# A change to a kernel

A Trainium2 kernel in raw Bass. Each change is traced through the code before it is run; then its result is given, and at the end why.

## The inputs

The reference program's inputs, by name, type and shape:

~~~text
r_dense_x: float32 [1024, 13]
r_discrete_x: int32 [1024, 26]
L0_rec_lin_emb: float32 [26, 100000, 1]
L0_rec_emb_W: float32 [26, 100000, 16]
L0_rec_dense_W: float32 [13, 1]
L0_rec_dense_b: float32 [1]
L0_rec_W1: float32 [429, 1024]
L0_rec_b1: float32 [1024]
L0_rec_bn1_g: float32 [1024]
L0_rec_bn1_b: float32 [1024]
L0_rec_W2: float32 [1024, 512]
L0_rec_b2: float32 [512]
L0_rec_bn2_g: float32 [512]
L0_rec_bn2_b: float32 [512]
L0_rec_W3: float32 [512, 256]
L0_rec_b3: float32 [256]
L0_rec_bn3_g: float32 [256]
L0_rec_bn3_b: float32 [256]
L0_rec_Wout: float32 [256, 1]
L0_rec_bout: float32 [1]
L0_rec_dense_proj: float32 [13, 16]
L0_rec_cin_W0: float32 [128, 39, 39]
L0_rec_cin_W1: float32 [128, 128, 39]
L0_rec_cin_W2: float32 [128, 128, 39]
L0_rec_cin_out_W: float32 [384, 1]
L0_rec_cin_out_b: float32 [1]
~~~

## The kernel

This version passes the check below. Parts that the changes do not touch are left out, as marked.

~~~python
import concourse.bass as bass
from concourse import mybir
from contextlib import ExitStack
import math
P = 128
B = 1024
NS = 26
ND = 13
N = NS + ND
D = 16
V = 100000
F = 128
NT = B // P
NPAIR = NT // 2
DG = 4
NG = D // DG
CW = DG * P
NCH = 2 * NG
ROT = 21
RPT = 3
KT = ROT // RPT
KR = RPT * N
KQ = 2 * N
SLOT = N + 1
XR = 2 * SLOT + 1
EW = SLOT * D
DIN = NS * D + ND
H1, H2, H3 = 1024, 512, 256
K0, K1, K2, K3 = 4, H1 // P, H2 // P, H3 // P
KLAST = DIN - (K0 - 1) * P
PW = 2 * P
ROWS = [K1, K1, K1, K2, K2, K2, K3, K3, K3, K3]
AT = [sum(ROWS[:i]) for i in range(len(ROWS) + 1)]
NPRM = AT[-1]
WO = AT[9]
RSQ = 1.0 / math.sqrt(1.0 + 1e-5)
LA = 4
RING = 7
assert RING > LA and (NCH * KT) % RING == 0
NW = 96
PLAN = {(c, 2): ("xt", c + 2) for c in range(NCH)} | {(c, 5): ("x3", c + 2) for c in range(NCH)}
PLAN |= {(c, 3): ("dn", (c + 2) // NG) for c in (NG - 2, 2 * NG - 2)}
PLAN |= {(3, 0): ("out", 1, 0), (3, 3): ("out", 1, 1), (3, 4): ("out", 1, 2), (3, 6): ("out", 1, 3),
         (4, 0): ("out", 1, 4), (4, 3): ("out", 1, 5), (4, 4): ("out", 1, 6), (4, 6): ("out", 1, 7),
         (5, 6): ("out", 2, 0), (6, 0): ("out", 2, 1), (6, 4): ("out", 2, 2), (6, 6): ("out", 2, 3),
         (7, 4): ("out", 3, 0), (7, 6): ("out", 3, 1)}
SPLITS = {(4, 2): (1, 0, K1 // 2), (5, 2): (1, K1 // 2, K1 // 2), (7, 1): (2, 0, K2)}
SW = N + ROT - 2
TB = 11
SELW = (KT + 1) * KR
def build(nc, dense_x, discrete_x, lin_emb, emb_W, dense_W, dense_b, W1, b1, g1, be1, W2, b2, g2, be2,
          W3, b3, g3, be3, Wout, bout, dense_proj, cin_W0, cin_W1, cin_W2, cin_out_W, cin_out_b,
          consts, out):
    fp32 = mybir.dt.float32
    fr = mybir.dt.float32r
    i32 = mybir.dt.int32
    ALU = mybir.AluOpType
    ACT = mybir.ActivationFunctionType
    AX = mybir.AxisListType
    emb_rows = emb_W.rearrange("f v d -> (f v) d")
    lin_rows = lin_emb.rearrange("f v d -> (f v) d")
    with ExitStack() as ctx:
        def sb(name, shape, dt=fp32):
            return ctx.enter_context(nc.sbuf_tensor(name, shape, dt))
        def pb(name, shape, dt=fp32):
            return ctx.enter_context(nc.psum_tensor(name, shape, dt))
        def sem(name):
            return ctx.enter_context(nc.semaphore(name))
        ident = sb("ident", [P, P])
        identr = sb("identr", [P, P], fr)
        cst = sb("cst", [XR, SELW])
        sel = sb("sel", [XR, KT + 1, KR], fr)
        ones = sb("ones", [P, 1])
        cinw = sb("cinw", [P, 3])
        prm = sb("prm", [P, NPRM])
        scale = sb("scale", [P, K1 + K2 + K3])
        shift = sb("shift", [P, K1 + K2 + K3])
        scalars = sb("scalars", [P, 3])
        bias = sb("bias", [P, 1])
        proj = sb("proj", [P, ND, D])
        dW = sb("dW", [P, ND])
        w2col = sb("w2col", [P, NW])
        Vx = sb("Vx", [P, NW])
        AH = sb("AH", [KR, KT, P], fr)
        AL = sb("AL", [KR, KT, P], fr)
        BH = sb("BH", [KR, KT, P], fr)
        BL = sb("BL", [KR, KT, P], fr)
        W1H = sb("W1H", [P, K0, H1], fr)
        W2H = sb("W2H", [P, K1, H2], fr)
        W3H = sb("W3H", [P, K2, H3], fr)
        with ExitStack() as early:
            d1raw, d2raw, d3raw = [early.enter_context(nc.sbuf_tensor(name, shape, fp32)) for name, shape in (
# ... lines 93 to 102 left out
        L = sb("L", [P, 2, NS])
        lin = sb("lin", [P, NPAIR, 2, NS])
        dlin = sb("dlin", [P, NT, ND])
        E = [sb(f"E{p}", [P, EW]) for p in range(2)]
        EE = [sb(f"EE{p}", [P, D, XR], fr) for p in range(2)]
        XT = [sb(f"XT{p}", [XR, CW], fr) for p in range(2)]
        X3 = [sb(f"X3{p}", [KR, CW]) for p in range(2)]
        Q = [sb(f"Q{s}", [KR, CW]) for s in range(4)]
        A0 = sb("A0", [P, K0, P])
        lsum = sb("lsum", [P, NT])
        dsum = sb("dsum", [P, NT])
        base = sb("base", [P, NT])
        res = sb("res", [P, NT])
        with ExitStack() as early:
            def eb(name, shape, dt=fp32):
                return early.enter_context(nc.sbuf_tensor(name, shape, dt))
            prm_rows = eb("prm_rows", [NPRM, P])
            byrow = eb("byrow", [P, N * (SW + 1)])
            bycol = eb("bycol", [P, N * (SW + 1)])
            rotw = eb("rotw", [P, ROT, N])
            w0raw = eb("w0raw", [P, N * N])
        QH = [sb(f"QH{s}", [KR, CW], fr) for s in range(RING)]
        QL = [sb(f"QL{s}", [KR, CW], fr) for s in range(RING)]
        with ExitStack() as early:
            raw = eb("raw", [P, 2 * F * N])
        w2raw, w1raw = raw[:, 0:F * N], raw[:, F * N:2 * F * N]
        x1 = sb("x1", [P, CW])
        A1 = sb("A1", [P, K1, PW])
# ... lines 131 to 136 left out
        psS = [pb(f"psS{s}", [P, 512]) for s in range(2)]
        psR = [pb(f"psR{s}", [P, 512]) for s in range(2)]
        psA = [pb(f"psA{s}", [P, 512]) for s in range(2)]
        psB = [pb(f"psB{s}", [P, 512]) for s in range(2)]
        idx_in = sem("idx_in")
        w2_in = sem("w2_in")
# ... lines 143 to 146 left out
        id_in = sem("id_in")
# ... lines 148 to 168 left out
        rotw_done = sem("rotw_done")
# ... lines 170 to 178 left out
        st_full = sem("st_full")
        st_free = sem("st_free")
        rot_full = sem("rot_full")
        mul_done = sem("mul_done")
# ... lines 183 to 190 left out
        in_l = sem("in_l")
        act_h = sem("act_h")
        act_l = sem("act_l")
        fin_ps = sem("fin_ps")
        fin_sb = sem("fin_sb")
        block = ctx.enter_context(nc.Block())
        jobs = [("xt", 0), ("dn", 0), ("x3", 0), ("xt", 1), ("x3", 1)]
        before = len(jobs)
        jobs += [PLAN[c, k] for c in range(NCH) for k in range(KT) if (c, k) in PLAN]
        job = {name: n for n, name in enumerate(jobs)}
        STP = len(jobs) - before
        last_jobs = [x for x in jobs if x[0] == "out" or x[1] < (NCH if x[0] != "dn" else 2)]
        last_job = {name: n for n, name in enumerate(last_jobs)}
        assert STP % 2 == 0
        assert all(job[kind, n + m] - STP <= job[kind, n]
                   for kind, n, m in (("xt", 0, NCH), ("xt", 1, NCH), ("x3", 0, NCH), ("x3", 1, NCH), ("dn", 0, 2)))
        def number(i, name):
            return (last_job if isinstance(i, int) and i == NPAIR - 1 else job)[name]
        def emptied(i, *name):
            return STP * i + number(i, name) + 1
        @block.sync
        def _(sp):
            sp.dma_start(idx[:, :, :], discrete_x.rearrange("(p t) f -> p t f", t=NT)).then_inc(idx_in, 16)
            sp.dma_start(w2raw, cin_W2.rearrange("g f m -> g (f m)")).then_inc(w2_in, 16)
            sp.dma_start(w0raw[:, :], cin_W0.rearrange("f m n -> f (m n)")).then_inc(w0_in, 16)
            sp.dma_start(ident[:, :], consts[:, SELW:SELW + P]).then_inc(id_in, 16)
            sp.dma_start(w1raw, cin_W1.rearrange("f c n -> f (c n)")).then_inc(w1_in, 16)
            sp.dma_start(cst[:, :], consts[0:XR, 0:SELW]).then_inc(cst_in, 16)
            sp.dma_start(dns[:, :, :], dense_x.rearrange("(p t) f -> p t f", t=NT)).then_inc(small_in, 16)
            sp.dma_start(proj[:, :, :].rearrange("p j d -> p (j d)"),
                         dense_proj.rearrange("j d -> (j d)").partition_broadcast(P)).then_inc(small_in, 16)
            sp.dma_start(d1raw[:, 0:K0 - 1, :],
                         W1[0:(K0 - 1) * P, :].rearrange("(k p) n -> p k n", p=P)).then_inc(d1_in, 16)
            sp.dma_start(d1raw[0:KLAST, K0 - 1, :], W1[(K0 - 1) * P:DIN, :]).then_inc(d1_in, 16)
            sp.dma_start(d2raw[:, :, :], W2.rearrange("(k p) n -> p k n", p=P)).then_inc(d2_in, 16)
            sp.dma_start(d3raw[:, :, :], W3.rearrange("(k p) n -> p k n", p=P)).then_inc(d3_in, 16)
            sp.dma_start(dW[:, :], dense_W.rearrange("j o -> (j o)").partition_broadcast(P)).then_inc(small_in, 16)
            for j, src in enumerate((dense_b, bout, cin_out_b)):
                sp.dma_start(scalars[:, j:j + 1], src.partition_broadcast(P)).then_inc(small_in, 16)
            sp.wait_ge(fin_sb, 1)
            sp.dma_start(out.rearrange("(p t) o -> p (t o)", t=NT), res[:, :]).then_inc(out_st, 16)
            sp.wait_ge(out_st, 16)
        @block.gpsimd
        def _(pool):
            def gather(dst, idx_col, rows, f, done):
                pool.indirect_dma_start(dst, None, rows, bass.IndirectOffsetOnAxis(ap=idx_col, axis=0),
                                        element_offset=f * V * rows.shape[1]).then_inc(done, 16)
            def gather_lin(dst):
                for p in range(2):
                    for f in range(NS):
                        gather(dst[:, p, f:f + 1], idx_lin[:, p, f:f + 1], lin_rows, f, lin_in)
            def gather_emb_next(i, copied):
                for p in range(2):
                    pool.wait_ge(emb_in[p], 16 * NS * i + 16 * NS)
                nc.gpsimd.tensor_copy(idx_emb[:, :, :], idx[:, bass.ds(2 * i + 2, 2), :]).then_inc(pool_step, 1)
                pool.wait_ge(pool_step, copied)
                for p in range(2):
                    pool.wait_ge(lo_done, 2 * i + p + 1)
                    pool.wait_ge(st_free, emptied(i, "dn", p))
                    pool.sem_inc(pool_go, 1)
                    for f in range(NS):
                        gather(E[p][:, f * D:(f + 1) * D], idx_emb[:, p, f:f + 1], emb_rows, f, emb_in[p])
            pool.wait_ge(idx_in, 16)
            nc.gpsimd.tensor_copy(idx_emb[:, :, :], idx[:, 0:2, :]).then_inc(pool_step, 1)
            nc.gpsimd.tensor_copy(idx_lin[:, :, :], idx[:, 0:2, :]).then_inc(pool_step, 1)
            pool.wait_ge(pool_step, 2)
            for p in range(2):
                for f in range(NS):
                    gather(E[p][:, f * D:(f + 1) * D], idx_emb[:, p, f:f + 1], emb_rows, f, emb_in[p])
            sub = nc.gpsimd.tensor_tensor
            pool.wait_ge(wh_done, 1)
            sub(W1L[:, 0:K0 - 1, :], d1raw[:, 0:K0 - 1, :], W1H[:, 0:K0 - 1, :].bitcast(fp32),
                ALU.subtract)
            sub(W1L[0:KLAST, K0 - 1, :], d1raw[0:KLAST, K0 - 1, :],
                W1H[0:KLAST, K0 - 1, :].bitcast(fp32), ALU.subtract).then_inc(wl_done, 1)
            pool.wait_ge(wh_done, 2)
            sub(W2L[:, :, :], d2raw[:, :, :], W2H[:, :, :].bitcast(fp32), ALU.subtract).then_inc(wl_done, 1)
            pool.wait_ge(wh_done, 3)
            sub(W3L[:, :, :], d3raw[:, :, :], W3H[:, :, :].bitcast(fp32), ALU.subtract).then_inc(wl_done, 1)
            gather_emb_next(0, 3)
            gather_lin(L)
            with pool.Fori(1, NPAIR - 1) as i:
                gather_emb_next(i, 3 * i + 1)
                pool.wait_ge(lin_in, 2 * 16 * NS * i)
                nc.gpsimd.tensor_copy(lin[:, bass.ds(i - 1, 1), :, :].rearrange("p a t f -> p (a t) f"),
                                      L[:, :, :]).then_inc(pool_step, 1)
                nc.gpsimd.tensor_copy(idx_lin[:, :, :], idx[:, bass.ds(2 * i, 2), :]).then_inc(pool_step, 1)
                pool.wait_ge(pool_step, 3 * i + 3)
                pool.sem_inc(pool_go, 1)
                gather_lin(L)
            pool.wait_ge(lin_in, 2 * 16 * NS * (NPAIR - 1))
            nc.gpsimd.tensor_copy(lin[:, NPAIR - 2, :, :], L[:, :, :]).then_inc(lin_done, 1)
            nc.gpsimd.tensor_copy(idx_lin[:, :, :], idx[:, 2 * NPAIR - 2:2 * NPAIR, :]).then_inc(pool_step, 1)
            pool.wait_ge(pool_step, 3 * (NPAIR - 1) + 1)
            gather_lin(lin[:, NPAIR - 1, :, :])
        def rt_bank(r):
            which, k = divmod(r, KT)
            ring = ([psR[0], psR[1], psS[0]], [psA[0], psB[0], psA[1], psB[1]])[which]
            return ring[k % len(ring)], r - len(ring) if k >= len(ring) else None
        @block.tensor
        def _(pe):
            mm = nc.tensor.matmul
            def rotations(which, tiles):
                pe.wait_ge(rotw_done, which + 1)
                for k in tiles:
                    r = which * KT + k
                    bank, before = rt_bank(r)
                    if before is not None:
                        pe.wait_ge(rt_lo, before + 1)
                    nc.tensor.transpose(bank[0:KR, 0:P],
                                        rotw[:, RPT * k:RPT * k + RPT, :].rearrange("c r i -> c (r i)"),
                                        ident[:, :]).then_inc(rt_ps, 1)
            pe.wait_ge(w2_col, 1)
            pe.wait_ge(w2_in, 16)
            w2v = w2raw.rearrange("g (f m) -> g m f", m=N)
            for m in range(N):
                last = mm(psS[1][:, m:m + NW], w2v[:, m, :], w2col[:, :], start=True, stop=True)
            last.then_inc(v_ps, 1)
            pe.wait_ge(id_in, 16)
            rotations(0, range(KT))
            pe.wait_ge(v_sb, 1)
            pe.wait_ge(w1_in, 16)
            w1v = w1raw.rearrange("f (c n) -> f n c", n=N)
            tb = [psA[0], psB[0], psA[1], psB[1]]
            for n in range(N):
                j = n % TB * SLOT
                last = mm(tb[n // TB][:, j:j + NW], w1v[:, n, :], Vx[:, :], start=True, stop=True)
                if (n + 1) % TB == 0 or n + 1 == N:
                    last.then_inc(t_ps, 1)
            pe.wait_ge(prm_in, 16 * len(ROWS))
            pe.wait_ge(rt_lo, KT)
            nc.tensor.transpose(psS[0][:, 0:NPRM], prm_rows[:, :], ident[0:NPRM, 0:NPRM]).then_inc(prm_ps, 1)
            def stage_bank(i, *name):
                n = number(i, name)
                if n >= 2:
                    pe.wait_ge(st_free, STP * i + n - 1)
                return psS[n % 2]
            def x_transpose(i, c):
                p, g = c // NG % 2, c % NG
                if g == 0:
                    pe.wait_ge(lo_done, 2 * i + c // NG + 1)
                ps = stage_bank(i, "xt", c)
                for d in range(DG):
                    last = mm(ps[0:XR, d * P:(d + 1) * P], EE[p][:, g * DG + d, :], identr[:, :],
                              start=True, stop=True)
                last.then_inc(st_full, 1)
            def dnn_transpose(i, t):
                ps = stage_bank(i, "dn", t)
                for k in range(K0):
                    last = nc.tensor.transpose(ps[:, k * P:(k + 1) * P], E[t % 2][:, k * P:(k + 1) * P], ident[:, :])
                last.then_inc(st_full, 1)
            def x_copies(i, c):
                pe.wait_ge(st_free, emptied(i, "xt", c))
                ps = stage_bank(i, "x3", c)
                mm(ps[0:KR, :], sel[:, KT, :], XT[c % 2][:, :], start=True, stop=True).then_inc(st_full, 1)
            def rotate(i, c, k):
                r = KT * c + k
                if k == 0:
                    pe.wait_ge(st_free, emptied(i, "xt", c))
                if r >= 2:
                    pe.wait_ge(mul_done, KT * NCH * i + r - 1)
                mm(psR[r % 2][0:KR, :], sel[:, k, :], XT[c % 2][:, :], start=True, stop=True).then_inc(rot_full, 1)
            def products(i, c, k):
                pe.wait_ge(ql_done, KT * (NCH * i + c) + k + 1)
                ka = KQ if k == KT - 1 else KR
                q = (KT * c + k) % RING
                h, l = QH[q][:, :], QL[q][:, :]
                first, lastk = k == 0, k == KT - 1
                mm(psA[c % 2][:, :], AH[0:ka, k, :], h[0:ka, :], start=first, stop=False)
                mm(psA[c % 2][:, :], AH[0:ka, k, :], l[0:ka, :], start=False, stop=False)
                mm(psA[c % 2][:, :], AL[0:ka, k, :], h[0:ka, :], start=False, stop=lastk)
                mm(psB[c % 2][:, :], BH[:, k, :], h, start=first, stop=False)
                mm(psB[c % 2][:, :], BH[:, k, :], l, start=False, stop=False)
                last = mm(psB[c % 2][:, :], BL[:, k, :], h, start=False, stop=lastk)
                if lastk:
                    last.then_inc(acc_done, 1)
            def outputs(i, n, m):
                kk = (K0, K1, K2)[n - 1]
                wh, wl, xh, xl = {1: (W1H, W1L, A0H, A0L), 2: (W2H, W2L, A1H, A1L), 3: (W3H, W3L, A2H, A2L)}[n]
                if m == 0:
                    pe.wait_ge(wl_done, n)
                    if n == 1:
                        pe.wait_ge(in_l, 2 * i + 2)
                    else:
                        pe.wait_ge(act_l, 3 * i + n)
                ps = stage_bank(i, "out", n, m)
                for k in range(kk):
# ... lines 378 to 381 left out
                    last = mm(ps[:, 0:PW], v, xh[0:rows, k, :], start=False, stop=k == kk - 1)
                last.then_inc(st_full, 1)
            pe.wait_ge(sel_done, 2)
            pe.wait_ge(prm_sb, 1)
            x_transpose(0, 0)
            dnn_transpose(0, 0)
            rotations(1, range(4))
            x_copies(0, 0)
            rotate(0, 0, 0)
            rotate(0, 0, 1)
            rotations(1, range(4, KT))
            x_transpose(0, 1)
            rotate(0, 0, 2)
            x_copies(0, 1)
            for k in range(3, LA):
                rotate(0, 0, k)
            pe.wait_ge(rt_lo, 2 * KT)
            run = {"xt": x_transpose, "dn": dnn_transpose, "x3": x_copies, "out": outputs}
            def pair(i, final):
                for c in range(NCH):
                    for k in range(KT):
                        ahead = KT * c + k + LA
                        if not (final and ahead >= KT * NCH):
                            rotate(i, *divmod(ahead, KT))
                        products(i, c, k)
                        what, *which = PLAN.get((c, k), (None,))
                        if what == "out" or what and not (final and c + 2 >= NCH):
                            run[what](i, *which)
                        if final and c + 1 == NCH and KT - LA <= k < KT - 1:
                            if k == KT - LA:
                                pe.wait_ge(mul_done, KT * NT * NG)
                            for t in (2 * (k - KT + LA), 2 * (k - KT + LA) + 1):
                                logits(psR[0], t).then_inc(fin_ps, 1)
            def logits(bank, t):
                for k in range(K3):
                    mm(bank[:, t:t + 1], A3[:, k, t // 2, t % 2 * P:(t % 2 + 1) * P],
                       prm[:, WO + k:WO + k + 1], start=k == 0, stop=False)
                pe.wait_ge(tot_done, (t + 1) * (NG - 1))
                return mm(bank[:, t:t + 1], red[:, t, :], ones[:, :], start=False, stop=True)
            with pe.Fori(0, NPAIR - 1) as i:
                pair(i, False)
            pair(NPAIR - 1, True)
            pe.wait_ge(st_free, emptied(NPAIR - 1, "out", 3, K3 - 1))
            for t in (NT - 2, NT - 1):
                logits(psR[1], t).then_inc(fin_ps, 1)
        @block.scalar
        def _(act):
# ... lines 429 to 436 left out
            act.wait_ge(cinw_in, 48)
            copy(w2col[:, 0:1], cinw[:, 2:3]).then_inc(w2_col, 1)
            copy(Vx[:, N:SLOT], cinw[:, 1:2])
            rows_of = byrow[:, 0:N * SW].rearrange("c (m n) -> c m n", n=SW)
            cols_of = bycol[:, 0:N * SW].rearrange("c (m n) -> c m n", n=SW)
            def square(src, n0):
                n = src.shape[1]
                turned = src.rearrange("c n m -> c m n")
                copy(rows_of[:, n0:n0 + n, 0:N], src)
                copy(rows_of[:, n0:n0 + n, N:SW], src[:, :, 0:SW - N])
                last = copy(cols_of[:, :, n0:n0 + n], turned)
                w = min(n, SW - N - n0)
                if w > 0:
                    last = copy(cols_of[:, :, N + n0:N + n0 + w], turned[:, :, 0:w])
                return last
            def high_rotations(which, tiles):
                for r in (which * KT + k for k in tiles):
                    act.wait_ge(rt_ps, r + 1)
                    copy((AH, BH)[which][:, r % KT, :], rt_bank(r)[0][0:KR, 0:P]).then_inc(rt_hi, 1)
            def high_weights(layer, k, m):
                raw, high, tiles, loaded, by = {1: (d1raw, W1H, K0, d1_in, 32), 2: (d2raw, W2H, K1, d2_in, 16),
                                                3: (d3raw, W3H, K2, d3_in, 16)}[layer]
                rows = KLAST if layer == 1 and k == K0 - 1 else P
                act.wait_ge(loaded, by)
                last = copy(high[0:rows, k:k + m, :], raw[0:rows, k:k + m, :])
                if k + m == tiles:
                    last.then_inc(wh_done, 1)
            def split_high(i, t):
                p = t % 2
                act.wait_ge(emb_in[p], 16 * NS * (i + t // 2 + 1))
                act.wait_ge(prod_done, 2 * i + t + 1)
                nc.scalar.copy(EE[p][:, :, 0:SLOT],
                               E[p][:, :].rearrange("b (n d) -> b d n", d=D)).then_inc(hi_done, 1)
            act.wait_ge(w0_in, 16)
            square(w0raw[:, :].rearrange("c (n m) -> c n m", m=N), 0).then_inc(sq_done, 1)
            act.wait_ge(id_in, 16)
            copy(identr[:, :], ident[:, :]).then_inc(sel_done, 1)
            act.wait_ge(v_ps, 1)
            copy(Vx[:, 0:N], psS[1][:, 0:N]).then_inc(v_sb, 1)
            high_rotations(0, range(KT))
            act.wait_ge(cst_in, 16)
            copy(sel[:, :, :].rearrange("r k m -> r (k m)"), cst[:, :]).then_inc(sel_done, 1)
            high_weights(1, 0, 1)
            act.wait_ge(rotw_done, 1)
            for j, ps in enumerate([psA[0], psB[0], psA[1], psB[1]]):
                n = min(TB, N - j * TB)
                act.wait_ge(t_ps, j + 1)
                bank = ps[:, 0:n * SLOT].rearrange("c (n m) -> c n m", m=SLOT)
                copy(rotw[:, ROT - 1, j * TB:j * TB + n], bank[:, :, N])
                last = square(bank[:, :, 0:N], j * TB)
                if j == 0:
                    high_weights(1, 1, 1)
                elif j == 1:
                    act.wait_ge(ones_set, 2)
                    split_high(0, 0)
            last.then_inc(sq_done, 1)
            act.wait_ge(prm_ps, 1)
            copy(prm[:, :], psS[0][:, 0:NPRM]).then_inc(prm_sb, 1)
            def full(i, *name):
                n = number(i, name)
                act.wait_ge(st_full, STP * i + n + 1)
                return psS[n % 2]
            def round_high(i, c, k):
                r = KT * c + k
                act.wait_ge(mul_done, KT * NCH * i + r + 1)
                copy(QH[r % RING][:, :], Q[r % 4][:, :]).then_inc(qh_done, 1)
            def empty_xt(i, c):
                copy(XT[c % 2][:, :], full(i, "xt", c)[0:XR, :]).then_inc(st_free, 1)
            def empty_x3(i, c):
                copy(X3[c % 2][:, :], full(i, "x3", c)[0:KR, :]).then_inc(st_free, 1)
            def empty_dnn(i, t):
                ps = full(i, "dn", t)
                if t:
                    act.wait_ge(in_l, 2 * i + t)
                copy(A0[:, :, :].rearrange("a k b -> a (k b)"), ps[:, :]).then_inc(st_free, 1)
            def high_dnn_input(i, t):
                p = t % 2
                act.wait_ge(st_free, emptied(i, "dn", t))
                copy(A0H[:, :, p * P:(p + 1) * P], A0[:, :, :]).then_inc(in_h, 1)
            def relu(i, n, m):
                o = (0, K1, K1 + K2)[n - 1] + m
                if n == 3:
                    dst = A3[:, m, bass.ds(i, 1), :].rearrange("c a b -> c (a b)")
                else:
                    dst = (A1, A2)[n - 1][:, m, :]
                nc.scalar.activation(dst, full(i, "out", n, m)[:, 0:PW], ACT.Relu, bias=shift[:, o:o + 1],
                                     scale=scale[:, o:o + 1]).then_inc(st_free, 1)
            def high_activations(i, n, m0, mt):
                act.wait_ge(st_free, emptied(i, "out", n, m0 + mt - 1))
                src, dst = ((A1, A1H), (A2, A2H))[n - 1]
                copy(dst[:, m0:m0 + mt, :], src[:, m0:m0 + mt, :]).then_inc(act_h, 1)
            run = {"xt": empty_xt, "dn": empty_dnn, "x3": empty_x3, "out": relu}
            empty_xt(0, 0)
            empty_dnn(0, 0)
            high_rotations(1, range(4))
            empty_x3(0, 0)
            high_rotations(1, range(4, KT))
            round_high(0, 0, 0)
            empty_xt(0, 1)
            round_high(0, 0, 1)
            empty_x3(0, 1)
            high_dnn_input(0, 0)
            high_weights(1, 2, 1)
            for k in range(2, LA):
                round_high(0, 0, k)
                high_weights(1, 3, 1) if k == 2 else high_weights(2, 0, 4)
            high_weights(2, 4, 4)
            high_weights(3, 0, 4)
            act.wait_ge(aff_done, 1)
            def pair(i, final):
                def empty(c, k):
                    what, *which = PLAN.get((c, k), (None,))
                    if what == "out" or what and not (final and c + 2 >= NCH):
                        run[what](i, *which)
                for c in range(NCH):
                    for k in range(KT):
                        ahead = KT * c + k + LA
                        if not (final and ahead >= KT * NCH):
                            round_high(i, *divmod(ahead, KT))
                        if k == 1 and c + 3 in (NG, 2 * NG) and not (final and c + 3 == 2 * NG):
                            split_high(i, (c + 3) // NG)
                        if k:
                            empty(c, k - 1)
                        if (c, k) in SPLITS:
                            high_activations(i, *SPLITS[c, k])
                        if k == 5 and PLAN.get((c, 3), ("",))[0] == "dn" and not (final and c + 2 >= NCH):
                            high_dnn_input(i, (c + 2) // NG)
                    act.wait_ge(acc_done, NCH * i + c + 1)
                    copy(x1[:, :], psA[c % 2][:, :]).then_inc(x1_done, 1)
                    empty(c, KT - 1)
            with act.Fori(0, NPAIR - 1) as i:
# ... lines 568 to 570 left out
        def _(dve):
# ... lines 572 to 574 left out
            nc.vector.memset(ones[:, :], 1.0).then_inc(ones_set, 1)
            dve.wait_ge(ones_set, 1)
            for p in range(2):
                nc.vector.memset(E[p][:, DIN:SLOT * D - ND * D], 0.0)
                last = nc.vector.tensor_copy(EE[p][:, :, XR - 1:XR], ones[:, :].rearrange("p (a b) -> p a b", a=1).broadcast_to([P, D, 1]))
            last.then_inc(ones_set, 1)
            rows_of = byrow[:, :].rearrange("c (i j) -> c j i", i=N)
            cols_of = bycol[:, :].rearrange("c (i j) -> c j i", i=N)
            def rotations(which):
                dve.wait_ge(sq_done, which + 1)
                nc.vector.tensor_copy(rotw[:, 0, :], rows_of[:, 0, :])
                tt(rotw[:, 1:ROT - 1, :], rows_of[:, 1:ROT - 1, :], cols_of[:, 1:ROT - 1, :],
                   ALU.add).then_inc(rotw_done, 1)
            def low_rotations(which, tiles):
                lo, hi = ((AL, AH), (BL, BH))[which]
                for r in (which * KT + k for k in tiles):
                    dve.wait_ge(rt_hi, r + 1)
                    tt(lo[:, r % KT, :], rt_bank(r)[0][0:KR, 0:P], hi[:, r % KT, :].bitcast(fp32),
                       ALU.subtract).then_inc(rt_lo, 1)
# ... lines 594 to 596 left out
            def dense_parts(i, t):
                p = t % 2
                x = dns[:, bass.ds(2 * i + t, 1), :].rearrange("b a j -> b (a j)")
                nc.vector.tensor_copy(E[p][:, NS * D:DIN], x)
                tt(E[p][:, (NS + 1) * D:].rearrange("b (j d) -> b j d", d=D),
                   dns[:, bass.ds(2 * i + t, 1), :].rearrange("b a j -> b j a").broadcast_to([P, ND, D]),
                   proj[:, :, :], ALU.mult).then_inc(prod_done, 1)
            def split_low(i, t):
                p = t % 2
                dve.wait_ge(hi_done, 2 * i + t + 1)
                tt(EE[p][:, :, SLOT:2 * SLOT], E[p][:, :].rearrange("b (n d) -> b d n", d=D),
                   EE[p][:, :, 0:SLOT].bitcast(fp32), ALU.subtract).then_inc(lo_done, 1)
            def multiply(i, c, k):
                r = KT * c + k
                if k == 0:
                    dve.wait_ge(st_free, emptied(i, "x3", c))
                if r >= 4:
                    dve.wait_ge(ql_done, KT * NCH * i + r - 3)
                dve.wait_ge(rot_full, KT * NCH * i + r + 1)
                tt(Q[r % 4][:, :], psR[r % 2][0:KR, :], X3[c % 2][:, :], ALU.mult).then_inc(mul_done, 1)
            def subtract(i, c, k):
                r = KT * c + k
                dve.wait_ge(qh_done, KT * NCH * i + r + 1)
                tt(QL[r % RING][:, :], Q[r % 4][:, :], QH[r % RING][:, :].bitcast(fp32),
                   ALU.subtract).then_inc(ql_done, 1)
            def chunk_sum(i, c):
                dve.wait_ge(x1_done, NCH * i + c + 1)
                nc.vector.scalar_tensor_tensor(x1[:, :], psB[c % 2][:, :], cinw[:, 0:1], x1[:, :],
                                               ALU.add, ALU.mult).then_inc(xy_done, 1)
                dve.wait_ge(xy_done, NCH * i + c + 1)
                total = red[:, bass.ds(2 * i + c // NG, 1), :].rearrange("c a b -> c (a b)")
                part = total if c % NG == 0 else redc[:, :]
                nc.vector.tensor_reduce(part, x1[:, :].rearrange("c (d b) -> c b d", d=DG), AX.X,
                                        ALU.add).then_inc(red_done, 1)
                if c % NG:
                    dve.wait_ge(red_done, NCH * i + c + 1)
                    tt(total, total, redc[:, :], ALU.add).then_inc(tot_done, 1)
            def low_dnn_input(i, t):
                dve.wait_ge(in_h, 2 * i + t + 1)
                s = slice(t % 2 * P, (t % 2 + 1) * P)
                tt(A0L[:, :, s], A0[:, :, :], A0H[:, :, s].bitcast(fp32), ALU.subtract).then_inc(in_l, 1)
            def low_activations(i, piece, n, m0, mt):
                dve.wait_ge(act_h, 3 * i + piece + 1)
                x, h, l = ((A1, A1H, A1L), (A2, A2H, A2L))[n - 1]
                tt(l[:, m0:m0 + mt, :], x[:, m0:m0 + mt, :], h[:, m0:m0 + mt, :].bitcast(fp32),
                   ALU.subtract).then_inc(act_l, 1)
            dve.wait_ge(small_in, 6 * 16)
            dense_parts(0, 0)
            split_low(0, 0)
# ... lines 646 to 652 left out
            low_dnn_input(0, 0)
            dve.wait_ge(prm_sb, 1)
            o = 0
            steps = 0
            for l, m in enumerate((K1, K2, K3)):
                nc.vector.tensor_scalar(scale[:, o:o + m], prm[:, AT[3 * l + 1]:AT[3 * l + 2]], RSQ, None,
                                        ALU.mult).then_inc(aff, 1)
                dve.wait_ge(aff, steps + 1)
                tt(shift[:, o:o + m], prm[:, AT[3 * l]:AT[3 * l + 1]], scale[:, o:o + m], ALU.mult).then_inc(aff, 1)
# ... lines 662 to 666 left out
            def pair(i, final):
                for c in range(NCH):
                    t = (c + 3) // NG
                    def between(k):
                        if c + 3 in (NG, 2 * NG) and not (final and t == 2):
                            if k == 0:
                                dense_parts(i, t)
                            if k == 2:
                                split_low(i, t)
                        if (c, k - 1) in SPLITS:
                            low_activations(i, list(SPLITS).index((c, k - 1)), *SPLITS[c, k - 1])
                        if k == 6 and PLAN.get((c, 3), ("",))[0] == "dn" and not (final and c + 2 >= NCH):
                            low_dnn_input(i, (c + 2) // NG)
                    for k in range(KT):
                        ahead = KT * c + k + LA
                        if k and not (final and ahead >= KT * NCH):
                            multiply(i, *divmod(ahead, KT))
                        if not (final and ahead > KT * NCH):
                            subtract(i, *divmod(ahead - 1, KT))
                        between(k)
                    if not (final and c + 1 == NCH):
                        multiply(i, c + 1, LA)
                    chunk_sum(i, c)
# ... lines 690 to 692 left out
            pair(NPAIR - 1, True)
            dve.wait_ge(lin_done, 1)
            dve.wait_ge(lin_in, 2 * 16 * NS * NPAIR)
            nc.vector.tensor_reduce(lsum[:, :], lin[:, :, :, :].rearrange("b q t f -> b (q t) f"), AX.X,
                                    ALU.add).then_inc(aff, 1)
            tt(dlin[:, :, :], dns[:, :, :], dW[:, :].rearrange("b (a j) -> b a j", a=1).broadcast_to([P, NT, ND]),
               ALU.mult).then_inc(aff, 1)
            nc.vector.tensor_reduce(bias[:, :], scalars[:, :], AX.X, ALU.add).then_inc(aff, 1)
            dve.wait_ge(aff, steps + 3)
            nc.vector.tensor_reduce(dsum[:, :], dlin[:, :, :], AX.X, ALU.add).then_inc(aff, 1)
            dve.wait_ge(aff, steps + 4)
            nc.vector.scalar_tensor_tensor(base[:, :], lsum[:, :], bias[:, 0:1], dsum[:, :], ALU.add,
                                           ALU.add).then_inc(aff, 1)
            dve.wait_ge(aff, steps + 5)
            dve.wait_ge(fin_ps, NT - 2)
            tt(res[:, 0:NT - 2], psR[0][:, 0:NT - 2], base[:, 0:NT - 2], ALU.add)
            dve.wait_ge(fin_ps, NT)
            tt(res[:, NT - 2:NT], psR[1][:, NT - 2:NT], base[:, NT - 2:NT], ALU.add).then_inc(fin_sb, 1)
def _consts():
    import numpy as np
    c = np.zeros((P, SELW + P), np.float32)
    slot = [f if f < NS else f + 1 for f in range(N)]
    for k in range(KT + 1):
        for j in range(RPT):
            for i in range(N):
                col = k * KR + j * N + i
                rot = RPT * k + j
                if k < KT and rot == ROT - 1:
                    c[XR - 1, col] = 1.0
                    continue
                f = slot[(i + rot) % N] if k < KT else slot[i]
                c[f, col] = c[SLOT + f, col] = 1.0
    c[:, SELW:] = np.eye(P, dtype=np.float32)
    return c
_INS = ["r_dense_x", "r_discrete_x"] + ["L0_rec_" + n for n in (
    "lin_emb", "emb_W", "dense_W", "dense_b", "W1", "b1", "bn1_g", "bn1_b", "W2", "b2", "bn2_g", "bn2_b",
    "W3", "b3", "bn3_g", "bn3_b", "Wout", "bout", "dense_proj", "cin_W0", "cin_W1", "cin_W2",
    "cin_out_W", "cin_out_b")]
def kernel(**inputs):
# ... lines 732 to 737 left out
    for name in _INS + ["consts"]:
        a = _consts() if name == "consts" else _np.ascontiguousarray(inputs[name])
        arrays[f"in_{name}"] = a
        args.append(nc.dram_tensor(f"in_{name}", a.shape, _mybir.dt.from_np(a.dtype), kind="ExternalInput").ap())
    args.append(nc.dram_tensor("out_0", (B, 1), _mybir.dt.float32, kind="ExternalOutput").ap())
# ... lines 743 to 746 left out
~~~

## The check

Each version is built for the chip and then run in the instruction-level simulator with its race detector on. The run must end, and the outputs must be finite and agree with the reference within bounds. A version can fail by a data race, a semaphore race, a deadlock, NaN or inf, wrong values, a read of memory that it has not written, or a refusal by the build. The simulator fills memory that was never written with NaN and refuses most reads of bytes that still belong to an earlier tile.

## Change 1, to the kernel above

~~~diff
--- before.py
+++ after.py
@@ -19,6 +19,8 @@
 ROT = 21
 RPT = 3
 KT = ROT // RPT
+NSEC = 4
+SHIFT = 9
 KR = RPT * N
 KQ = 2 * N
 SLOT = N + 1
@@ -38,16 +40,22 @@
 RING = 7
 assert RING > LA and (NCH * KT) % RING == 0
 NW = 96
-PLAN = {(c, 2): ("xt", c + 2) for c in range(NCH)} | {(c, 5): ("x3", c + 2) for c in range(NCH)}
+PLAN = {(c, 2): ("xt", c + 2) for c in range(NCH)} | {(c, 5): ("f0", c + 2) for c in range(NCH)}
+PLAN |= {(c, 1): ("f1", c + 1) for c in range(NCH)}
 PLAN |= {(c, 3): ("dn", (c + 2) // NG) for c in (NG - 2, 2 * NG - 2)}
 PLAN |= {(3, 0): ("out", 1, 0), (3, 3): ("out", 1, 1), (3, 4): ("out", 1, 2), (3, 6): ("out", 1, 3),
          (4, 0): ("out", 1, 4), (4, 3): ("out", 1, 5), (4, 4): ("out", 1, 6), (4, 6): ("out", 1, 7),
          (5, 6): ("out", 2, 0), (6, 0): ("out", 2, 1), (6, 4): ("out", 2, 2), (6, 6): ("out", 2, 3),
          (7, 4): ("out", 3, 0), (7, 6): ("out", 3, 1)}
 SPLITS = {(4, 2): (1, 0, K1 // 2), (5, 2): (1, K1 // 2, K1 // 2), (7, 1): (2, 0, K2)}
+def first_rotation(k):
+    return k % 2 * SHIFT + k // 2 * RPT if k < KT - 1 else 2 * SHIFT
+def kept(final, job):
+    return job[0] == "out" or not final or job[1] < (2 if job[0] == "dn" else NCH)
 SW = N + ROT - 2
 TB = 11
-SELW = (KT + 1) * KR
+SELW = (NSEC + 2) * KR
+assert KT == 2 * NSEC - 1 and SHIFT == RPT * (NSEC - 1) and ROT == 2 * SHIFT + RPT
 def build(nc, dense_x, discrete_x, lin_emb, emb_W, dense_W, dense_b, W1, b1, g1, be1, W2, b2, g2, be2,
           W3, b3, g3, be3, Wout, bout, dense_proj, cin_W0, cin_W1, cin_W2, cin_out_W, cin_out_b,
           consts, out):
@@ -69,7 +77,7 @@
         ident = sb("ident", [P, P])
         identr = sb("identr", [P, P], fr)
         cst = sb("cst", [XR, SELW])
-        sel = sb("sel", [XR, KT + 1, KR], fr)
+        sel = sb("sel", [XR, NSEC + 2, KR], fr)
         ones = sb("ones", [P, 1])
         cinw = sb("cinw", [P, 3])
         prm = sb("prm", [P, NPRM])
@@ -79,7 +87,6 @@
         bias = sb("bias", [P, 1])
         proj = sb("proj", [P, ND, D])
         dW = sb("dW", [P, ND])
-        w2col = sb("w2col", [P, NW])
         Vx = sb("Vx", [P, NW])
         AH = sb("AH", [KR, KT, P], fr)
         AL = sb("AL", [KR, KT, P], fr)
@@ -106,7 +113,8 @@
         E = [sb(f"E{p}", [P, EW]) for p in range(2)]
         EE = [sb(f"EE{p}", [P, D, XR], fr) for p in range(2)]
         XT = [sb(f"XT{p}", [XR, CW], fr) for p in range(2)]
-        X3 = [sb(f"X3{p}", [KR, CW]) for p in range(2)]
+        F0 = [sb(f"F0{p}", [KR, CW]) for p in range(2)]
+        F1 = sb("F1", [KR, CW])
         Q = [sb(f"Q{s}", [KR, CW]) for s in range(4)]
         A0 = sb("A0", [P, K0, P])
         lsum = sb("lsum", [P, NT])
@@ -121,6 +129,7 @@
             bycol = eb("bycol", [P, N * (SW + 1)])
             rotw = eb("rotw", [P, ROT, N])
             w0raw = eb("w0raw", [P, N * N])
+            w2col = eb("w2col", [P, NW])
         QH = [sb(f"QH{s}", [KR, CW], fr) for s in range(RING)]
         QL = [sb(f"QL{s}", [KR, CW], fr) for s in range(RING)]
         with ExitStack() as early:
@@ -194,16 +203,17 @@
         fin_ps = sem("fin_ps")
         fin_sb = sem("fin_sb")
         block = ctx.enter_context(nc.Block())
-        jobs = [("xt", 0), ("dn", 0), ("x3", 0), ("xt", 1), ("x3", 1)]
+        jobs = [("xt", 0), ("dn", 0), ("f0", 0), ("f1", 0), ("xt", 1), ("f0", 1)]
         before = len(jobs)
         jobs += [PLAN[c, k] for c in range(NCH) for k in range(KT) if (c, k) in PLAN]
         job = {name: n for n, name in enumerate(jobs)}
         STP = len(jobs) - before
-        last_jobs = [x for x in jobs if x[0] == "out" or x[1] < (NCH if x[0] != "dn" else 2)]
+        last_jobs = [x for x in jobs if kept(True, x)]
         last_job = {name: n for n, name in enumerate(last_jobs)}
         assert STP % 2 == 0
         assert all(job[kind, n + m] - STP <= job[kind, n]
-                   for kind, n, m in (("xt", 0, NCH), ("xt", 1, NCH), ("x3", 0, NCH), ("x3", 1, NCH), ("dn", 0, 2)))
+                   for kind, n, m in (("xt", 0, NCH), ("xt", 1, NCH), ("f0", 0, NCH), ("f0", 1, NCH),
+                                    ("f1", 0, NCH), ("dn", 0, 2)))
         def number(i, name):
             return (last_job if isinstance(i, int) and i == NPAIR - 1 else job)[name]
         def emptied(i, *name):
@@ -285,7 +295,7 @@
             gather_lin(lin[:, NPAIR - 1, :, :])
         def rt_bank(r):
             which, k = divmod(r, KT)
-            ring = ([psR[0], psR[1], psS[0]], [psA[0], psB[0], psA[1], psB[1]])[which]
+            ring = ([psR[0], psR[1], psS[0], psS[1]], [psA[0], psB[0], psA[1], psB[1]])[which]
             return ring[k % len(ring)], r - len(ring) if k >= len(ring) else None
         @block.tensor
         def _(pe):
@@ -298,7 +308,7 @@
                     if before is not None:
                         pe.wait_ge(rt_lo, before + 1)
                     nc.tensor.transpose(bank[0:KR, 0:P],
-                                        rotw[:, RPT * k:RPT * k + RPT, :].rearrange("c r i -> c (r i)"),
+                                        rotw[:, first_rotation(k):first_rotation(k) + RPT, :].rearrange("c r i -> c (r i)"),
                                         ident[:, :]).then_inc(rt_ps, 1)
             pe.wait_ge(w2_col, 1)
             pe.wait_ge(w2_in, 16)
@@ -306,8 +316,6 @@
             for m in range(N):
                 last = mm(psS[1][:, m:m + NW], w2v[:, m, :], w2col[:, :], start=True, stop=True)
             last.then_inc(v_ps, 1)
-            pe.wait_ge(id_in, 16)
-            rotations(0, range(KT))
             pe.wait_ge(v_sb, 1)
             pe.wait_ge(w1_in, 16)
             w1v = w1raw.rearrange("f (c n) -> f n c", n=N)
@@ -317,6 +325,11 @@
                 last = mm(tb[n // TB][:, j:j + NW], w1v[:, n, :], Vx[:, :], start=True, stop=True)
                 if (n + 1) % TB == 0 or n + 1 == N:
                     last.then_inc(t_ps, 1)
+                if n + 1 == TB:
+                    pe.wait_ge(id_in, 16)
+                    rotations(0, range(4))
+                elif n + 1 == 2 * TB:
+                    rotations(0, range(4, KT))
             pe.wait_ge(prm_in, 16 * len(ROWS))
             pe.wait_ge(rt_lo, KT)
             nc.tensor.transpose(psS[0][:, 0:NPRM], prm_rows[:, :], ident[0:NPRM, 0:NPRM]).then_inc(prm_ps, 1)
@@ -339,17 +352,18 @@
                 for k in range(K0):
                     last = nc.tensor.transpose(ps[:, k * P:(k + 1) * P], E[t % 2][:, k * P:(k + 1) * P], ident[:, :])
                 last.then_inc(st_full, 1)
-            def x_copies(i, c):
+            def first_factor(i, c, f):
                 pe.wait_ge(st_free, emptied(i, "xt", c))
-                ps = stage_bank(i, "x3", c)
-                mm(ps[0:KR, :], sel[:, KT, :], XT[c % 2][:, :], start=True, stop=True).then_inc(st_full, 1)
-            def rotate(i, c, k):
-                r = KT * c + k
-                if k == 0:
+                ps = stage_bank(i, f"f{f}", c)
+                mm(ps[0:KR, :], sel[:, NSEC + f, :], XT[c % 2][:, :], start=True, stop=True).then_inc(st_full, 1)
+            def second_factor(i, c, v):
+                r = NSEC * c + v
+                if v == 0:
                     pe.wait_ge(st_free, emptied(i, "xt", c))
                 if r >= 2:
-                    pe.wait_ge(mul_done, KT * NCH * i + r - 1)
-                mm(psR[r % 2][0:KR, :], sel[:, k, :], XT[c % 2][:, :], start=True, stop=True).then_inc(rot_full, 1)
+                    tile = KT * ((r - 2) // NSEC) + min(2 * ((r - 2) % NSEC) + 1, KT - 1)
+                    pe.wait_ge(mul_done, KT * NCH * i + tile + 1)
+                mm(psR[r % 2][0:KR, :], sel[:, v, :], XT[c % 2][:, :], start=True, stop=True).then_inc(rot_full, 1)
             def products(i, c, k):
                 pe.wait_ge(ql_done, KT * (NCH * i + c) + k + 1)
                 ka = KQ if k == KT - 1 else KR
@@ -386,27 +400,25 @@
             x_transpose(0, 0)
             dnn_transpose(0, 0)
             rotations(1, range(4))
-            x_copies(0, 0)
-            rotate(0, 0, 0)
-            rotate(0, 0, 1)
+            first_factor(0, 0, 0)
+            second_factor(0, 0, 0)
+            first_factor(0, 0, 1)
             rotations(1, range(4, KT))
+            second_factor(0, 0, 1)
             x_transpose(0, 1)
-            rotate(0, 0, 2)
-            x_copies(0, 1)
-            for k in range(3, LA):
-                rotate(0, 0, k)
+            first_factor(0, 1, 0)
             pe.wait_ge(rt_lo, 2 * KT)
-            run = {"xt": x_transpose, "dn": dnn_transpose, "x3": x_copies, "out": outputs}
+            run = {"xt": x_transpose, "dn": dnn_transpose, "out": outputs,
+                   "f0": lambda i, c: first_factor(i, c, 0), "f1": lambda i, c: first_factor(i, c, 1)}
             def pair(i, final):
                 for c in range(NCH):
                     for k in range(KT):
                         ahead = KT * c + k + LA
-                        if not (final and ahead >= KT * NCH):
-                            rotate(i, *divmod(ahead, KT))
+                        if ahead % KT % 2 == 0 and not (final and ahead >= KT * NCH):
+                            second_factor(i, ahead // KT, ahead % KT // 2)
                         products(i, c, k)
-                        what, *which = PLAN.get((c, k), (None,))
-                        if what == "out" or what and not (final and c + 2 >= NCH):
-                            run[what](i, *which)
+                        if (c, k) in PLAN and kept(final, PLAN[c, k]):
+                            run[PLAN[c, k][0]](i, *PLAN[c, k][1:])
                         if final and c + 1 == NCH and KT - LA <= k < KT - 1:
                             if k == KT - LA:
                                 pe.wait_ge(mul_done, KT * NT * NG)
@@ -473,7 +485,6 @@
             copy(identr[:, :], ident[:, :]).then_inc(sel_done, 1)
             act.wait_ge(v_ps, 1)
             copy(Vx[:, 0:N], psS[1][:, 0:N]).then_inc(v_sb, 1)
-            high_rotations(0, range(KT))
             act.wait_ge(cst_in, 16)
             copy(sel[:, :, :].rearrange("r k m -> r (k m)"), cst[:, :]).then_inc(sel_done, 1)
             high_weights(1, 0, 1)
@@ -482,13 +493,18 @@
                 n = min(TB, N - j * TB)
                 act.wait_ge(t_ps, j + 1)
                 bank = ps[:, 0:n * SLOT].rearrange("c (n m) -> c n m", m=SLOT)
-                copy(rotw[:, ROT - 1, j * TB:j * TB + n], bank[:, :, N])
                 last = square(bank[:, :, 0:N], j * TB)
                 if j == 0:
+                    high_rotations(0, range(4))
                     high_weights(1, 1, 1)
                 elif j == 1:
+                    high_rotations(0, range(4, KT))
                     act.wait_ge(ones_set, 2)
                     split_high(0, 0)
+            for j, ps in enumerate([psA[0], psB[0], psA[1], psB[1]]):
+                n = min(TB, N - j * TB)
+                last = copy(rotw[:, ROT - 1, j * TB:j * TB + n],
+                            ps[:, 0:n * SLOT].rearrange("c (n m) -> c n m", m=SLOT)[:, :, N])
             last.then_inc(sq_done, 1)
             act.wait_ge(prm_ps, 1)
             copy(prm[:, :], psS[0][:, 0:NPRM]).then_inc(prm_sb, 1)
@@ -502,8 +518,9 @@
                 copy(QH[r % RING][:, :], Q[r % 4][:, :]).then_inc(qh_done, 1)
             def empty_xt(i, c):
                 copy(XT[c % 2][:, :], full(i, "xt", c)[0:XR, :]).then_inc(st_free, 1)
-            def empty_x3(i, c):
-                copy(X3[c % 2][:, :], full(i, "x3", c)[0:KR, :]).then_inc(st_free, 1)
+            def empty_first(i, c, f):
+                dst = (F0[c % 2], F1)[f]
+                copy(dst[:, :], full(i, f"f{f}", c)[0:KR, :]).then_inc(st_free, 1)
             def empty_dnn(i, t):
                 ps = full(i, "dn", t)
                 if t:
@@ -525,16 +542,18 @@
                 act.wait_ge(st_free, emptied(i, "out", n, m0 + mt - 1))
                 src, dst = ((A1, A1H), (A2, A2H))[n - 1]
                 copy(dst[:, m0:m0 + mt, :], src[:, m0:m0 + mt, :]).then_inc(act_h, 1)
-            run = {"xt": empty_xt, "dn": empty_dnn, "x3": empty_x3, "out": relu}
+            run = {"xt": empty_xt, "dn": empty_dnn, "out": relu,
+                   "f0": lambda i, c: empty_first(i, c, 0), "f1": lambda i, c: empty_first(i, c, 1)}
             empty_xt(0, 0)
             empty_dnn(0, 0)
             high_rotations(1, range(4))
-            empty_x3(0, 0)
+            empty_first(0, 0, 0)
+            empty_first(0, 0, 1)
             high_rotations(1, range(4, KT))
             round_high(0, 0, 0)
             empty_xt(0, 1)
             round_high(0, 0, 1)
-            empty_x3(0, 1)
+            empty_first(0, 1, 0)
             high_dnn_input(0, 0)
             high_weights(1, 2, 1)
             for k in range(2, LA):
@@ -545,9 +564,8 @@
             act.wait_ge(aff_done, 1)
             def pair(i, final):
                 def empty(c, k):
-                    what, *which = PLAN.get((c, k), (None,))
-                    if what == "out" or what and not (final and c + 2 >= NCH):
-                        run[what](i, *which)
+                    if (c, k) in PLAN and kept(final, PLAN[c, k]):
+                        run[PLAN[c, k][0]](i, *PLAN[c, k][1:])
                 for c in range(NCH):
                     for k in range(KT):
                         ahead = KT * c + k + LA
@@ -583,8 +601,10 @@
             def rotations(which):
                 dve.wait_ge(sq_done, which + 1)
                 nc.vector.tensor_copy(rotw[:, 0, :], rows_of[:, 0, :])
-                tt(rotw[:, 1:ROT - 1, :], rows_of[:, 1:ROT - 1, :], cols_of[:, 1:ROT - 1, :],
-                   ALU.add).then_inc(rotw_done, 1)
+                for lo, hi, a, b, n in ((1, SHIFT, 0, 0, N), (SHIFT, 2 * SHIFT, 0, SHIFT, N - SHIFT),
+                                        (SHIFT, 2 * SHIFT, N - SHIFT, 0, SHIFT), (2 * SHIFT, ROT - 1, 0, 0, N)):
+                    last = tt(rotw[:, lo:hi, b:b + n], rows_of[:, lo:hi, a:a + n], cols_of[:, lo:hi, a:a + n], ALU.add)
+                last.then_inc(rotw_done, 1)
             def low_rotations(which, tiles):
                 lo, hi = ((AL, AH), (BL, BH))[which]
                 for r in (which * KT + k for k in tiles):
@@ -608,12 +628,15 @@
                    EE[p][:, :, 0:SLOT].bitcast(fp32), ALU.subtract).then_inc(lo_done, 1)
             def multiply(i, c, k):
                 r = KT * c + k
-                if k == 0:
-                    dve.wait_ge(st_free, emptied(i, "x3", c))
+                f, v = (k % 2, k // 2)
+                if k < 2:
+                    dve.wait_ge(st_free, emptied(i, f"f{f}", c))
                 if r >= 4:
                     dve.wait_ge(ql_done, KT * NCH * i + r - 3)
-                dve.wait_ge(rot_full, KT * NCH * i + r + 1)
-                tt(Q[r % 4][:, :], psR[r % 2][0:KR, :], X3[c % 2][:, :], ALU.mult).then_inc(mul_done, 1)
+                if f == 0:
+                    dve.wait_ge(rot_full, NSEC * (NCH * i + c) + v + 1)
+                tt(Q[r % 4][:, :], psR[(NSEC * c + v) % 2][0:KR, :], (F0[c % 2], F1)[f][:, :],
+                   ALU.mult).then_inc(mul_done, 1)
             def subtract(i, c, k):
                 r = KT * c + k
                 dve.wait_ge(qh_done, KT * NCH * i + r + 1)
@@ -712,15 +735,15 @@
     import numpy as np
     c = np.zeros((P, SELW + P), np.float32)
     slot = [f if f < NS else f + 1 for f in range(N)]
-    for k in range(KT + 1):
+    for k in range(NSEC + 2):
         for j in range(RPT):
             for i in range(N):
                 col = k * KR + j * N + i
-                rot = RPT * k + j
-                if k < KT and rot == ROT - 1:
+                if k == NSEC - 1 and j == RPT - 1:
                     c[XR - 1, col] = 1.0
                     continue
-                f = slot[(i + rot) % N] if k < KT else slot[i]
+                by = (2 * SHIFT + j if k == NSEC - 1 else RPT * k + j) if k < NSEC else (0, -SHIFT)[k - NSEC]
+                f = slot[(i + by) % N]
                 c[f, col] = c[SLOT + f, col] = 1.0
     c[:, SELW:] = np.eye(P, dtype=np.float32)
     return c
~~~

### Trace

1. The diff, hunk by hunk.
 - Constants: `NSEC`=4, `SHIFT`=9. `PLAN` gets `f0` at (c,5) and `f1` at (c,1). `SELW` becomes 6*117=702, and `sel`/`cst` shrink.
 - `w2col` moves into the early region that `QH`/`QL` reuse. `X3` becomes `F0` (two buffers) plus a single `F1`.
 - Jobs are renumbered. `rt_bank` ring 0 gains `psS[1]`. Transposes use `first_rotation(k)`.
 - PE `rotations(0)` moves between the T matmuls. `rotate` becomes `second_factor`, with new `mul_done` waits; the preamble is reordered.
 - ACT: `high_rotations(0)` is split, the `rotw[:, ROT - 1]` copies move to a later loop, and `empty_first` is new.
 - DVE: `rotations` becomes four adds, and `multiply` has new operands and waits. `_consts` is rewritten.

2. Is the algebra right? `first_rotation` gives 0,9,3,12,6,15,18 for k=0..6, so 0..20 are covered once. Section v holds x[i+3v+j]; F0 holds x[i]; F1 holds x[i-9]. For k=3 (v=1, f=1) the product is x[i-9]*x[i+3+j]. With i'=i-9 that is rotation 12+j, whose weight must sit at row i'+9. The adds for 9..17 put source 0..29 at 9..38 and source 30..38 at 0..8, which is that shift. Tile 6 uses section 3 with by=18,19 and the constant at j=2, against F0. `(0,-SHIFT)[k-NSEC]` gives both first factors. The values agree.

3. Job numbers: xt0=0, dn0=1, f0_0=2, f1_0=3, xt1=4, f0_1=5, f1_1=6, xt2=7, f0_2=8, ..., dn1=14, ..., xt8=36, dn2=37, f0_8=39, f1_8=41, xt9=42, f0_9=44, last 45. STP=40, even. The assert compares -4≤0, 2≤4, -1≤2, 4≤5, 1≤3, -3≤1: all hold. No `PLAN` key collides at k=1. In the final pair `kept` drops the same jobs on PE, on ACT and in `last_jobs`, so bank parities agree.

4. Can `second_factor` overwrite a `psR` bank still being read? For r=2 (c=0, v=2) the wait is `mul_done`>=2, tiles 0 and 1. For r=4 (c=1, v=0) tile = 5, wait 6. For r=5, r-2=3, min(7,6)=6, wait 7. For r=32 in pair i, r-2=30 gives 49+5=54, wait 56i+55. Each is the last reader of that bank. `multiply` with f=1 has no `rot_full` wait, but the even tile just before it on the same in-order DVE queue waited for the same section. `rot_full` counts 32 per pair.

5. Single `F1`: is it overwritten while chunk c still reads it? Its last reader is tile (c,5). ACT empties f1_{c+1} in `empty(c, 1)` at k=2, after `round_high(i, c, 6)` waited `mul_done`>=7c+7. That closes the hazard. The next read, tile (c+1,1) at DVE k=4, waits `emptied(i, "f1", c + 1)`; for c=7, non-final, that is 40i+42, job f1_8. `F0[c % 2]` is rewritten at ACT (c,6) after `round_high` of (c+1,3). Closed.

6. `XT[c % 2]` is rewritten by xt_{c+2} at (c,2). The last reader, section 3 of c, is issued at k=2 before the transposes; the Trainium skill's tensor engine page says matmuls complete in program order, and ACT waits for `st_full` from the later one. Section 2 goes at k=0, sections 0 and 1 of c+1 at k=3 and k=5, and f1_{c+1} at (c,1): all before the matching rewrite.

7. Is there a cycle in steady state? PE (c,3) needs tile (c,5), made at DVE (c,1). PE (c,5) needs tile (c,6), DVE (c,2). DVE (c,4) needs f1_{c+1}, ACT (c,2), PE (c,1). In the dense chunk, PE (3,3), job 19, needs job 17 emptied at ACT (3,2), which needs tile (3,6). PE (3,6), job 22, needs job 20, ACT (3,5), which needs tile (4,2), whose section went out at PE (3,5). No loop. (4,1), job 24, needs job 22, emptied after the x1 copy. The chain always points backwards.

8. Startup. V lies in `psS[1]`; ring 0 now uses that bank at k=3. PE passes `v_sb` first, so ACT has read it. Tiles 4,5,6 wait `rt_lo`>=1,2,3. ACT serves `high_rotations(0, range(4))` after t_ps 1, and PE issues those transposes straight after n=10. t_ps 2 precedes PE's tiles 4..6. The DVE calls of `low_rotations` are left out; the passing order must already serve `rt_lo` before `split_low(0, 0)`, and PE's needs do not grow. No cycle shows in the printed lines.

9. The `rotw[:, ROT - 1]` copies now follow `high_rotations(0, range(4, KT))`, which waits `rt_ps` 7, so PE has finished reading. `sq_done` 2 comes last, so DVE overwrites `rotw` only afterwards, and `byrow` is rewritten only after `rotw_done` 1. Row 20 in pass 0 goes only to rows 78..116 of `AH`/`AL` tile 6; `ka` = 78 leaves them out. Before the change pass 0 also ran ahead of ACT's row-20 copies.

10. Preamble: f0_0 (n=2) needs `st_free` 1, f1_0 (n=3) needs 2, xt1 (n=4) needs 3, f0_1 (n=5) needs 4 and xt1 emptied, 5. ACT empties in the order xt0, dn0, f0_0, f1_0, xt1, f0_1. f1_0 is issued before `rotations(1, range(4, KT))`, so a `multiply(0, 0, 1)` placed early on DVE is served. `psS[0]` for prm waits `rt_lo` 7, which also frees `psS[1]`.

11. `w2col` in the early region: does it fit beneath `QH`/`QL`, or does it reach `raw`, which the w2 DMA fills? Bytes: 512+9204+9204+3276+6084+384=28664. `QH`+`QL` = 14*2048=28672. It fits with 8 bytes to spare if tensors are packed. If starts were rounded to 32 bytes it would end at 28736, 64 bytes into `w2raw`, racing the DMA. The printed lines do not show rounding. If packed, it lies in `QL[6]`, first written long after `v_ps`. Main space, packed: -936-936+2048-384 = -208 bytes, no growth. This point stays open as the residual risk.

12. Operands: the four adds are SBUF, start at partition 0 and have 3-D patterns; `multiply` has one PSUM input. Final logits wait `mul_done` 224 = 56*4, and no tile reads `psR` afterwards. Legal.

13. Weighing: no printed line fails. The riskiest new access is the single `F1` overwrite, closed by `act.wait_ge(mul_done, ...)` in `round_high` before `empty(c, k - 1)`. The one remaining doubt is the 8-byte margin of `w2col`, which would show as a data race. The forecast is a pass.

Verdict before the run: it passes the check (chance of passing: 80 in 100).

### Result

The version failed with a data race.

~~~text
RaceCondition: Single-core race (core 0)
WRITE(raw) without proper synchronization with prior op WRITE(w2col) which is DVE instruction #1, but this WRITE is only synchronized with DVE instructions through #0. The current op is SDMA packets on HWDGE queue of SP (qSPDynamicHW) engines 0,1,2,3,4,5,6,7,8,9,10,11,12,13,14,15 (#1 on engine 0).
Prior Instruction I-3957 : DVE Memset out=[dt.float32@w2col_set:[[96, 128], [1, 96]]] mode=Const constant=0 
Current Instruction I-53 :  SP DMACopy out=[dt.float32@raw_set:[[9984, 128], [1, 4992]]] in=[dt.float32@in_L0_rec_cin_W2_set:[[4992, 128], [1, 4992]]] queue=qSPDynamicHW mode=Copy oob_is_err=True cce_op=AluOpType.bypass single_packet=False ant_dge_precooked=True  update:S[w2_in]+=16
~~~

## Trying a fix

Step 11 found this fault and left it open. `raw` is the tensor that the SP DMA I-53 writes, and `w2col` is what the DVE memset I-3957 wrote: the rounded end, 28736, passes the 28672 bytes of `QH` and `QL`. `w2col` needs 384 bytes that no startup DMA touches; `A0` offers them without growth.

~~~diff
--- before.py
+++ after.py
@@ -118,4 +118,5 @@
         Q = [sb(f"Q{s}", [KR, CW]) for s in range(4)]
         A0 = sb("A0", [P, K0, P])
+        w2col = A0[:, 0, 0:NW]
         lsum = sb("lsum", [P, NT])
         dsum = sb("dsum", [P, NT])
@@ -130,5 +131,4 @@
             rotw = eb("rotw", [P, ROT, N])
             w0raw = eb("w0raw", [P, N * N])
-            w2col = eb("w2col", [P, NW])
         QH = [sb(f"QH{s}", [KR, CW], fr) for s in range(RING)]
         QL = [sb(f"QL{s}", [KR, CW], fr) for s in range(RING)]
~~~

`A0` is first written by ACT in `empty_dnn(0, 0)`, after `act.wait_ge(v_ps, 1)`, so PE has finished reading `w2col`. The early region drops to 28324 bytes with each start rounded, short of `raw`, and the main space stays as it was. The new risks are a left-out use of `w2col` that does not accept a view, a left-out early write of `A0`, and a startup fault in the left-out DVE order that this race hid. All look small. Chance of passing: 86 in 100.

The patched version passed the check.

The run confirms that `w2col` as a view of `A0` clears the race and that the left-out uses accept a view. It does not prove the rounding, and the patched version was not run on a chip. This is a cure: `w2col` no longer shares bytes with `raw`, and no wait was added. The change keeps its saving in permanent space; it gives up the early list for `w2col`.

## Why change 1 failed

The rule that decides the case is the message's: two writes to the same bytes need an order between them. SP issues the load of `w2raw` with no wait in front of it; the Memset is among the left-out lines and is known from the message. Before the change the early list held 28280 bytes packed, or 28324 with each start rounded to 32 bytes. Both are below 28672, so the space of `QH` and `QL` kept every early tensor clear of `raw`. The rounding stays inferred.

On a chip the order decides (not run). If the load lands last, only columns 80 to 95 of `w2col` change, and their products miss the `psS[1][:, 0:N]` that is read. If the Memset lands last, the first 16 values of `w2raw` in each partition become zero and the results are wrong.

The trace in hindsight. Step 11 asked the right question and computed the failing case, then wrote that "The printed lines do not show rounding" and left it open. Step 13 ranked the `F1` overwrite as the riskiest access and forecast a pass. Exact packing was assumed without support. The sizes 9204, 3276 and 6084 are not multiples of 32, and a margin of 8 bytes fails if alignment adds more than 8 bytes in all. The step also did not ask which instruction fills `w2col`'s other columns or what orders it against the early load.

Steps 8 and 10 rest partly on DVE calls in left-out lines, so the printed code alone does not prove them. The patched version passed with those lines unchanged, so the check found no fault there. The recount of main space, -208 bytes if packed, is the same for the patched version.

To carry over. When a tensor is added to a region that overlays later buffers, add up both sides with each start rounded for alignment, and check what orders its accesses against those of the tensor that follows, an early DMA included. An overlap is harmless where they are ordered and the data of each is no longer needed when the other is written. A margin of a few bytes over several odd-sized tensors should be treated as a possible overlap until the rounding is known.
